# A change to a kernel

A Trainium2 kernel in raw Bass. Each change is traced through the code before it is run; then its result is given, and at the end why.

## The inputs

From the reference program:

~~~python
kernel_name = 'mk_xattn_ffn_d1_seqx_r4_0ca18f'
~~~

The reference program's inputs, by name, type and shape:

~~~text
x: float32 [16, 128, 1024]
ctx_4096: float32 [16, 128, 1024]
L0_xattn_Wq: float32 [512, 128]
L0_xattn_Wk: float32 [512, 128]
L0_xattn_Wv: float32 [512, 128]
L0_xattn_Wo: float32 [128, 512]
L0_xattn_bo: float32 [128]
L0_xattn_g: float32 [1, 128, 1]
L0_ffn_Wq: float32 [64, 1024]
L0_ffn_Wr: float32 [48, 64]
L0_ffn_aux_keys: float32 [256, 64]
L0_ffn_aux_values: float32 [256, 1024]
L0_ffn_Wvd: float32 [64, 1024]
L0_ffn_Wvu: float32 [1024, 64]
L0_ffn_Wu1: float32 [256, 1024]
L0_ffn_bu1: float32 [256]
L0_ffn_Wu2: float32 [1, 256]
L0_ffn_bu2: float32 [1]
L0_ffn_gate_w1: float32 []
L0_ffn_gate_bias: float32 []
L0_ffn_log_rel: float32 [256]
~~~

## The kernel

This version passes the check below. Parts that the changes do not touch are left out, as marked.

~~~python
import concourse.bass as bass
from concourse import mybir
from contextlib import ExitStack
F32 = mybir.dt.float32
F32R = mybir.dt.float32r
ALU = mybir.AluOpType
ACT = mybir.ActivationFunctionType
AX = mybir.AxisListType.X
P = 128
B = 16
C = 128
N = 1024
H, DH = 8, 64
HD = H * DH
T = HD // P
J = N // P
HALF = N // 2
PAIR = 2 * H
EARLY = 8
YB = 4
BY_VECTOR = 2
BLK = 32
QUAD = P // BLK
MOVED = 16 * QUAD * QUAD
LN_EPS = 1e-5
NORM_FLOOR = 1e-24
BOT, RDIM, NSLOT, TOPK, VB = 64, 48, 256, 8, 64
UH = N // 4
UQ = UH + BOT
NEG = -3.0e38
TAU_LOW, TAU_HIGH, EARLY_EXIT = 0.5, 2.0, 0.05
def wait(engine, sem, value):
    if value > 0:
        engine.wait_ge(sem, value)
def place(h):
    return (h % 2) * (H // 2) + h // 2
def attention_ffn_kernel(nc, x, ctx_rows, ctx_cols, WqT_raw, WkT_raw, Wv_rows, WoT_rows, bo_row, g_col, Wuq_cols,
# ... lines 38 to 40 left out
    with ctx:
        def sb(name, shape, dt=F32, scope=ctx):
            return scope.enter_context(nc.sbuf_tensor(name, shape, dt))
        def sem(name):
            return ctx.enter_context(nc.semaphore(name))
        X = sb("x_all", [P, B, N])
        ident = sb("ident", [P, P])
        ones = sb("ones", [P, P])
        half_neg = sb("half_neg", [P, B])
        mv2 = sb("mv2", [P, B, 2])
        rstd2 = sb("rstd2", [P, B, 1])
        nb2 = sb("nb2", [P, B, 1])
        VV = sb("VV", [P, NSLOT // P, P])
        scoreB = sb("scoreB", [P, 2 * NSLOT])
# ... lines 55 to 59 left out
        bo_bc = sb("bo_bc", [P, C])
        g_in = sb("g_in", [P, 1])
        gs = sb("gs", [P, 1])
# ... lines 63 to 65 left out
        nkm = sb("nkm", [P, T])
# ... lines 67 to 80 left out
        ctx_in = sb("ctx_in", [P, N], scope=att)
        ctx_hi = sb("ctx_hi", [P, 2, N], F32R, att)
        ctx_lo = sb("ctx_lo", [P, 2, N], F32R, att)
        WkT = [sb(f"WkT{s}", [P, HD], F32R, att) for s in ("_hi", "_lo")]
        ek = sb("ek", [P, 2, N], scope=att)
# ... lines 86 to 88 left out
        WqT = [sb(f"WqT{s}", [P, HD], F32R, att) for s in ("_hi", "_lo")]
# ... lines 90 to 92 left out
        U = sb("U", [P, H, C], scope=att)
# ... lines 94 to 96 left out
        WqT_in, WkT_in = stage[:, 0:HD], stage[:, HD:2 * HD]
        Wv_in = stage[:, 2 * HD:3 * HD].rearrange("p (t c) -> p t c", t=T)
        WoT_in = stage[:, 3 * HD:4 * HD].rearrange("p (t c) -> p t c", t=T)
        stage2 = X[:, B - 4:, :].rearrange("p b n -> p (b n)")
        valuesT = stage2[:, 0:2 * N].rearrange("p (j s) -> p j s", j=J)
        WvdT = stage2[:, 2 * N:2 * N + HD].rearrange("p (j d) -> p j d", j=J)
        keysT = stage2[0:BOT, 2 * N + HD:2 * N + HD + NSLOT]
        WrT = stage2[0:BOT, 3 * N:3 * N + RDIM]
        Wr_in = stage2[0:RDIM, 3 * N + 64:3 * N + 64 + BOT]
        rkT = stage2[0:RDIM, 3 * N + 256:3 * N + 256 + NSLOT]
        ffn = ExitStack()
        Wuq_in = sb("Wuq_in", [P, J, UQ], scope=ffn)
        WuqT = [sb(f"WuqT{s}", [P, J, UQ], F32R, ffn) for s in ("_hi", "_lo")]
        q_rows = sb("q_rows", [P, B, P], scope=ffn)
        hbuf = sb("hbuf", [P, 2, N], scope=ffn)
        bu1 = sb("bu1", [P, UH], scope=ffn)
        hT = [sb(f"hT{s}", [P, 2, J, C], F32R, ffn) for s in ("_hi", "_lo")]
        Wu2 = sb("Wu2", [P, UH], scope=ffn)
        units = sb("units", [P, 2, UH], scope=ffn)
# ... lines 116 to 122 stand in the diff
        half3 = sb("half3", [P, 3], scope=ffn)
        varh = sb("varh", [P, B], scope=ffn)
        logv = sb("logv", [P, B], scope=ffn)
        logsum = sb("logsum", [P, 1], scope=ffn)
        logmean = sb("logmean", [P, 1], scope=ffn)
        logrec = sb("logrec", [P, 1], scope=ffn)
        normv = sb("normv", [P, B], scope=ffn)
# ... lines 130 to 140 left out
        zT = sb("zT", [P, 2, C], F32R, ffn)
# ... lines 142 to 144 left out
        ffn.close()
# ... lines 146 to 148 left out
        q_slot = ps("q_slot", [P, N])
        k_slot = ps("k_slot", [P, N])
        turn = ps("turn", [P, N])
# ... lines 152 to 157 stand in the diff
            return 4 * (b - B - 1) + i
        small = [gm[:, :], ob[:, :]]
        w_psum = turn[:, 0:NSLOT]
# ... lines 161 to 170 stand in the diff
        x_in = [sem(f"x_in{k}") for k in range(2)]
        ctx_loaded = sem("ctx_loaded")
        ctxT_in = [sem(f"ctxT_in{k}") for k in range(2)]
        wuq_in = sem("wuq_in")
        ffn_in = sem("ffn_in")
        wvu_in = sem("wvu_in")
        out_stored = [sem(f"out_stored{k}") for k in range(YB)]
        consts = sem("consts")
        k_weights = sem("k_weights")
        q_weights = sem("q_weights")
        gs_done = sem("gs_done")
        u_prod = sem("u_prod")
        u_done = sem("u_done")
        vv_prod = sem("vv_prod")
        vv_copied = sem("vv_copied")
        rk_prod = sem("rk_prod")
        rk_copied = sem("rk_copied")
        b1_prod = sem("b1_prod")
        score_ready = sem("score_ready")
        score_zeros = sem("score_zeros")
# ... lines 191 to 198 left out
        ctx_hi_done = sem("ctx_hi_done")
        ctx_lo_done = sem("ctx_lo_done")
        k_prod = sem("k_prod")
        k_max = sem("k_max")
        k_exp = sem("k_exp")
        k_T = sem("k_T")
        k_moved = [sem(f"k_moved{k}") for k in range(2)]
# ... lines 206 to 222 left out
        bo_halved = sem("bo_halved")
# ... lines 224 to 235 left out
        wuq_hi = sem("wuq_hi")
        wuq_lo = sem("wuq_lo")
        query_ones = sem("query_ones")
        half3_done = sem("half3_done")
        varh_step = sem("varh_step")
# ... lines 241 to 252 left out
        rows_T = sem("rows_T")
        query_done = sem("query_done")
# ... lines 255 to 261 left out
        scores = sem("scores")
# ... lines 263 to 265 left out
        logits_ready = sem("logits_ready")
# ... lines 267 to 272 left out
        wvu_hi = sem("wvu_hi")
# ... lines 274 to 281 left out
        PERIODS = B + 3
        TABLES, FFN_DMAS = 5, 5
        def has(b):
            return 0 <= b < B
        @block.sync
        def _(sp):
# ... lines 288 to 296 left out
            def move_k(b, half):
                sp.wait_ge(k_T, 4 * b + 2 * half + 2)
                wait(sp, g_prod, 2 * (b - 1) + half + 1)
                for q in range(QUAD):
                    for a in range(QUAD):
                        sp.dma_start(ekT[q * BLK:(q + 1) * BLK, 2 * half:2 * half + 2, a, :],
                                     kt[a * BLK:(a + 1) * BLK, 2 * half:2 * half + 2,
                                        q * J * BLK:(q + 1) * J * BLK]).then_inc(k_moved[half], 16)
# ... lines 305 to 328 stand in the diff
                move_k(b, 0)
                if b >= 2:
# ... lines 331 to 334 left out
            for half in range(2):
# ... lines 336 to 355 left out
            for k in range(YB):
                sp.wait_ge(out_stored[k], 16 * (B // YB + (k >= YB - BY_VECTOR)))
        @block.tensor
        def _(pe):
            def product(dst, lhs, rhs):
                nc.tensor.matmul(dst, lhs[0], rhs[0], start=True, stop=False)
                nc.tensor.matmul(dst, lhs[1], rhs[0], start=False, stop=False)
# ... lines 363 to 372 stand in the diff
                pe.wait_ge(x_split, b + 1)
                wait(pe, q_sub, 4 * b + i)
                for n in range(2):
                    rows = slice((2 * i + n) * P, (2 * i + n + 1) * P)
                    last = product(q_slot[:, n * HALF:(n + 1) * HALF],
                                   [xn_hi[:, b % 2, rows], xn_lo[:, b % 2, rows]], [w[:, :] for w in WqT])
                last.then_inc(q_prod, 1)
            def q_turn(b, i):
                pe.wait_ge(q_mul, 4 * b + i + 1)
                for t in range(T):
                    for n in range(2):
                        last = nc.tensor.transpose(turn[:, (2 * t + n) * P:(2 * t + n + 1) * P],
                                                   qs_sb[:, i % 2, n * HALF + t * P:n * HALF + (t + 1) * P],
                                                   ident[:, :])
                last.then_inc(q_T, 1)
            def g_part(b, half, js):
                if js[0] == 0:
# ... lines 390 to 397 stand in the diff
                    last = nc.tensor.matmul(gm[:, cols], ctxT[:, b % 2, j, :], ekT[:, 2 * half:2 * half + 2, :, j * BLK:(j + 1) * BLK],
                                            start=(j == 0), stop=(j == J - 1))
                if js[-1] == J - 1:
                    last.then_inc(g_prod, 1)
            def m_product(b):
                pe.wait_ge(g_copied, b + 1)
                for h in range(H):
                    r = DH * (h % 2)
                    last = nc.tensor.matmul(gm[r:r + DH, (h // 2) * C:(h // 2 + 1) * C],
                                            g_sb[:, h * DH:(h + 1) * DH], U[:, place(h), :], start=True, stop=True)
                last.then_inc(m_prod, 1)
            def o_pair(b, i):
                pe.wait_ge(q_copied, 4 * b + i + 1)
# ... lines 411 to 417 stand in the diff
                    for t in range(T):
                        last = nc.tensor.matmul(ob[:, (j % 4) * C:(j % 4 + 1) * C],
                                                q_hd[:, t, j * P:(j + 1) * P], mt_sb[:, b % 2, t, :],
                                                start=(t == 0), stop=(t == T - 1))
                last.then_inc(o_prod, 1)
            def o_turn(b):
                pe.wait_ge(o_scaled, b + 1)
                for j in range(J):
                    last = nc.tensor.transpose(turn[:, j * P:(j + 1) * P], o_sb[:, b % 2, j, :], ident[:, :])
                last.then_inc(o_T, 1)
            def head_products():
# ... lines 429 to 435 stand in the diff
                pe.wait_ge(table_in, 16 * TABLES)
                for s in range(NSLOT // P):
                    for j in range(J):
# ... lines 439 to 448 stand in the diff
                wait(pe, hT_lo_done, b - 1)
                for j in range(J):
                    last = nc.tensor.transpose(slot[k][:, j * P:(j + 1) * P], hbuf[:, k, j * P:(j + 1) * P],
                                               ident[:, :])
                last.then_inc(h_T, 1)
            def hidden_products(b, k):
# ... lines 455 to 460 left out
                for j in range(J):
                    for n, (a, c) in enumerate(((0, 0), (1, 0), (0, 1))):
                        last = nc.tensor.matmul(dst[:, 0:UQ], hT[a][:, k, j, :], WuqT[c][:, j, :],
                                                start=(j == 0 and n == 0), stop=(j == J - 1 and n == 2))
                last.then_inc(units_prod, 1)
# ... lines 466 to 472 stand in the diff
                nc.tensor.matmul(score_psum(b), query[:, b, :], scoreB[:, :], start=True, stop=True).then_inc(scores, 1)
            def hidden_step(b):
                if b == EARLY + 5:
                    pe.wait_ge(logsum_done, 1)
                    pe.wait_ge(query_done, 2 * (b - EARLY - 1))
# ... lines 478 to 482 left out
                if b < B:
                    if b == 0:
                        pe.wait_ge(mt_copied, 2 * B)
                        pe.wait_ge(wuq_hi, 1)
# ... lines 487 to 493 stand in the diff
                        pe.wait_ge(o_copied, 2 * B)
# ... lines 495 to 507 stand in the diff
            def take_turn(user, b, i=0):
                if used:
# ... lines 510 to 516 stand in the diff
                for i in range(4):
# ... lines 518 to 538 stand in the diff
                        take_turn(o_turn, e)
# ... lines 540 to 550 stand in the diff
                        h_transpose(0, 0)
                    if early_step(b, i) >= 0:
                        hidden_step(early_step(b, i))
            for b in range(EARLY, B + 1):
                hidden_step(b)
# ... lines 556 to 562 left out
            def z_product(b, k):
                pe.wait_ge(wT_copied, b + 1)
                wait(pe, z_split, b)
                for s in range(NSLOT // P):
                    last = nc.tensor.matmul(z_psum, VV[:, s, :], wT[:, k, s, :], start=(s == 0),
                                            stop=(s == NSLOT // P - 1))
                last.then_inc(z_prod, 1)
            def f_product(b, k):
# ... lines 571 to 573 left out
                wait(pe, f_scaled, b - 1)
# ... lines 575 to 582 stand in the diff
            pe.wait_ge(query_done, B)
# ... lines 584 to 591 stand in the diff
                    w_transpose(i - 1, (i - 1) % 2)
# ... lines 593 to 595 left out
        def _(act):
# ... lines 597 to 600 left out
            def x_layernorm(b):
                act.wait_ge(x_rstd, b + 1)
                act.wait_ge(x_nb, b + 1)
                wait(act, x_split, b)
                wait(act, l2_sum, b - 2)
                nc.scalar.activation(xn[:, :], X[:, b, :], ACT.Identity, bias=nb[:, :],
                                     scale=rstd[:, :]).then_inc(x_norm, 1)
            def x_high(b):
                act.wait_ge(x_norm, b + 1)
                wait(act, q_prod, 4 * (b - 1))
                nc.scalar.copy(xn_hi[:, b % 2, :], xn[:, :]).then_inc(x_hi, 1)
            def k_exponential(b, i):
# ... lines 613 to 619 stand in the diff
                wait(act, m_prod, b)
                nc.scalar.copy(g_sb[:, :], gm[:, :]).then_inc(g_copied, 1)
            def q_exponential(b, i):
                act.wait_ge(q_sub, 4 * b + i + 1)
                nc.scalar.activation(qs_sb[:, i % 2, :], qs_sb[:, i % 2, :], ACT.Exp).then_inc(q_exp, 1)
# ... lines 625 to 652 left out
            def unit_sum(b, k):
                act.wait_ge(gelu_weighted, b + 1)
                nc.scalar.activation(units[:, k, :], units[:, k, :], ACT.Identity,
                                     accum_out=learned[:, b, :]).then_inc(learned_done, 1)
            def hidden_step(b):
# ... lines 658 to 663 left out
                if has(b - 1):
# ... lines 665 to 676 stand in the diff
                act.wait_ge(come, 16)
# ... lines 678 to 683 stand in the diff
                    if i == 0 and has(e):
# ... lines 685 to 687 left out
                    qb, qi = (p, i - 1) if i else (o, 3)
                    if has(qb):
                        q_exponential(qb, qi)
# ... lines 691 to 693 left out
                        ctx_high(b + 1)
# ... lines 695 to 713 stand in the diff
                    if b == B and i == 3:
                        for half in range(2):
                            act.wait_ge(k_moved[half], MOVED * B)
                        h_scale(0, 0)
                        h_scale(1, 1)
                    if early_step(b, i) >= 0:
                        hidden_step(early_step(b, i))
# ... lines 721 to 735 left out
            def f_scale(b, k):
# ... lines 737 to 739 left out
                nc.scalar.mul(y_out[:, b % YB, :], slot[k][:, :], oscale[:, b, :]).then_inc(f_scaled, 1)
            for i in range(1, B + 2 + BY_VECTOR):
# ... lines 742 to 747 stand in the diff
                                         scale=0.5).then_inc(gate_tanh, 1)
                if i == 2:
                    act.wait_ge(gate_arg, 1)
                    nc.scalar.activation(gb[:, :], ga[:, :], ACT.Tanh, bias=half3[:, 2:3],
                                         scale=half3[:, 1:2]).then_inc(gate_tanh, 1)
# ... lines 753 to 759 left out
        def _(pool):
            def ctx_low(b):
                pool.wait_ge(ctx_hi_done, b + 1)
                nc.gpsimd.tensor_tensor(ctx_lo[:, b % 2, :], ctx_in[:, :], ctx_hi[:, b % 2, :].bitcast(F32),
                                        ALU.subtract).then_inc(ctx_lo_done, 1)
            def rstd_pow(b):
                pool.wait_ge(x_mv, b + 1)
                wait(pool, x_norm, b)
                wait(pool, x_nb, b)
                nc.gpsimd.tensor_scalar(ve[:, :], mv1[:, 1:2], LN_EPS, None, ALU.add).then_inc(x_ve, 1)
                pool.wait_ge(x_ve, b + 1)
                nc.gpsimd.tensor_tensor(rstd[:, :], ve[:, :], half_neg[:, 0:1], ALU.pow).then_inc(x_rstd, 1)
            def x_low(b):
                pool.wait_ge(x_hi, b + 1)
                nc.gpsimd.tensor_tensor(xn_lo[:, b % 2, :], xn[:, :], xn_hi[:, b % 2, :].bitcast(F32),
                                        ALU.subtract).then_inc(x_split, 1)
# ... lines 776 to 788 left out
            def rstd2_pow(b):
# ... lines 790 to 792 left out
                nc.gpsimd.tensor_tensor(rstd2[:, b, :], ve2[:, :], half_neg[:, 0:1], ALU.pow).then_inc(rstd2_done, 1)
# ... lines 794 to 797 left out
            nc.gpsimd.memset(ones[:, :], 1.0).then_inc(consts, 1)
# ... lines 799 to 820 stand in the diff
                            pool.wait_ge(k_moved[half], MOVED * B)
                        nc.gpsimd.memset(q_rows[:, :, BOT:P], 1.0).then_inc(query_ones, 1)
                    if early_step(b, i) >= 0:
                        hidden_sum(early_step(b, i))
            rstd2_pow(B - 1)
            for b in range(EARLY, B):
# ... lines 827 to 833 stand in the diff
                pool.wait_ge(y_done, b + 1)
# ... lines 835 to 837 left out
        def _(dve):
            V = nc.vector
            def x_statistics(b):
                dve.wait_ge(x_in[b % 2], 16 * (b // 2 + 1))
                for s in range(2):
                    V.bn_stats(st1[:, 6 * s:6 * s + 6], X[:, b, s * HALF:(s + 1) * HALF]).then_inc(x_stats, 1)
                dve.wait_ge(x_stats, 2 * (b + 1))
                wait(dve, x_nb, b)
                wait(dve, x_rstd, b)
                V.bn_aggr(mv1[:, :], st1[:, :]).then_inc(x_mv, 1)
            def x_bias(b):
                dve.wait_ge(x_rstd, b + 1)
                wait(dve, x_norm, b)
                V.scalar_tensor_tensor(nb[:, :], mv1[:, 0:1], -1.0, rstd[:, :], ALU.mult,
# ... lines 852 to 858 stand in the diff
                V.transpose(kt[:, i, :], ek[:, i % 2, :]).then_inc(k_T, 1)
            def k_scale(b):
                dve.wait_ge(k_exp, 4 * (b + 1))
                V.reciprocal(krec[:, :], ksum[:, b % 2, :]).then_inc(krec_done, 1)
                dve.wait_ge(krec_done, b + 1)
                wait(dve, mt_copied, 2 * b)
                V.tensor_scalar_mul(kscale[:, :], krec[:, :], float(DH) ** -0.5).then_inc(kscale_done, 1)
            def mt_scale(b):
                dve.wait_ge(m_prod, b + 1)
                dve.wait_ge(kscale_done, b + 1)
                dve.wait_ge(bo_halved, 1)
                wait(dve, o_prod, 4 * (b - 1))
                V.scalar_tensor_tensor(mt_sb[:, b % 2, 0, :], gm[:, 0:C], kscale[:, 0:1], bo_bc[:, :], ALU.mult,
                                       ALU.add).then_inc(mt_copied, 1)
                V.tensor_tensor(mt_sb[:, b % 2, 1:T, :], gm[:, C:].rearrange("p (t c) -> p t c", c=C),
                                kscale[:, 1:T].unsqueeze(2).broadcast_to([P, T - 1, C]),
                                ALU.mult).then_inc(mt_copied, 1)
# ... lines 876 to 885 left out
            def q_reciprocal(b, i):
                n = 4 * b + i
                dve.wait_ge(q_exp, n + 1)
                wait(dve, q_rec, n)
                V.tensor_reduce(qsum[:, :], qs_sb[:, i % 2, :].rearrange("p (m d) -> p m d", d=DH), AX,
                                ALU.add).then_inc(q_sum, 1)
                dve.wait_ge(q_sum, n + 1)
                wait(dve, q_mul, n - 1)
                V.reciprocal(qrec[:, i % 2, :], qsum[:, :]).then_inc(q_rec, 1)
            def norm_sum(b):
                dve.wait_ge(o_squared, b + 1)
                wait(dve, rn_pow, b)
                V.tensor_reduce(l2[:, :], sq_sb, AX, ALU.add).then_inc(l2_sum, 1)
            def residual(b):
                dve.wait_ge(o_T, b + 1)
                V.scalar_tensor_tensor(X[:, b, :], turn[:, :], gs[:, :], X[:, b, :], ALU.mult,
                                       ALU.add).then_inc(x1_done, 1)
            def statistics(b):
                dve.wait_ge(x1_done, b + 1)
                wait(dve, mv2_done, b)
                for s in range(2):
                    V.bn_stats(st2[:, 6 * s:6 * s + 6], X[:, b, s * HALF:(s + 1) * HALF]).then_inc(stats2, 1)
                dve.wait_ge(stats2, 2 * (b + 1))
                V.bn_aggr(mv2[:, b, :], st2[:, :]).then_inc(mv2_done, 1)
            def scale_bias(b):
                dve.wait_ge(rstd2_done, b + 1)
                dve.wait_ge(mv2_done, b + 1)
                V.scalar_tensor_tensor(nb2[:, b, :], mv2[:, b, 0:1], -1.0, rstd2[:, b, :], ALU.mult,
                                       ALU.mult).then_inc(nb2_done, 1)
            def hT_low(b, k):
                dve.wait_ge(hT_hi_done, b + 1)
                wait(dve, units_prod, b - 1)
                V.tensor_tensor(hT[1][:, k, :, :], slot[k][:, :].rearrange("p (j c) -> p j c", j=J),
                                hT[0][:, k, :, :].bitcast(F32), ALU.subtract).then_inc(hT_lo_done, 1)
            def unit_bias(b, k):
                dve.wait_ge(units_prod, b + 1)
                wait(dve, learned_done, b - 1)
                V.tensor_tensor(units[:, k, :], unit_psum(b)[:, 0:UH], bu1[:, :], ALU.add).then_inc(units_biased, 1)
            def query_rows(b):
# ... lines 925 to 1016 stand in the diff
                dve.wait_ge(normv_step, 1)
                V.reciprocal(logrec[:, :], logmean[:, :]).then_inc(normv_step, 1)
                dve.wait_ge(normv_step, 2)
                V.tensor_scalar(varh[:, :], logv[:, :], logrec[:, :], 0.5, ALU.mult, ALU.mult).then_inc(normv_step, 1)
                dve.wait_ge(normv_step, 3)
                V.tensor_scalar_add(normv[:, :], varh[:, :], 1.25).then_inc(normv_step, 1)
# ... lines 1023 to 1065 left out
            def finish(b, k):
# ... lines 1067 to 1069 left out
                wait(dve, out_stored[b % YB], 16 * (b // YB))
                for half in range(2):
# ... lines 1072 to 1088 stand in the diff
                if i == 2:
                    gate_value()
# ... lines 1091 to 1118 left out
        "Wvd_cols": tiles(a["L0_ffn_Wvd"].T),
        "values_cols": tiles(a["L0_ffn_aux_values"].T),
# ... lines 1121 to 1144 left out
~~~

## The check

Each version is built for the chip and then run in the instruction-level simulator with its race detector on. The run must end, and the outputs must be finite and agree with the reference within bounds. A version can fail by a data race, a semaphore race, a deadlock, NaN or inf, wrong values, a read of memory that it has not written, or a refusal by the build. The simulator fills memory that was never written with NaN and refuses most reads of bytes that still belong to an earlier tile. The race detector takes semaphore waits and drains, with what follows from them, as order. Queue order serves between TensorE's matmuls and transposes, except in the row-tile case below; on another engine it does not order a compute instruction's write after an earlier compute instruction's read, whatever the distance. It also counts as data races, when nothing orders them, two engines on one PSUM bank and 32-partition quadrant, reads included; two matmuls from different row tiles of one tiling mode into one bank and quadrant; and two Pool instructions in which different Q7 cores both read or both write the same 16 partitions, the cores being counted from each operand's start partition. A wait on an engine's compute instruction covers its earlier compute instructions. Most reads of SBUF or PSUM bytes last written under another tensor's name are refused, padding included.

## Change 1, to the kernel above

~~~diff
--- before.py
+++ after.py
@@ -116,7 +116,7 @@
         query = sb("query", [P, B, C], scope=ffn)
         WvuT_in = sb("WvuT_in", [P, N], scope=ffn)
         WvuT_hi = sb("WvuT_hi", [P, N], F32R, ffn)
-        WvuT_lo = sb("WvuT_lo", [VB, N], F32R, ffn)
+        WvuT_lo = sb("WvuT_lo", [P, N], F32R, ffn)
         bu2 = sb("bu2", [P, 1], scope=ffn)
         gate_w = sb("gate_w", [P, 1], scope=ffn)
         gate_b = sb("gate_b", [P, 1], scope=ffn)
@@ -152,6 +152,8 @@
         gm = ps("gm", [P, HALF])
         ob = ps("ob", [P, HALF])
         slot = [k_slot, q_slot]
+        def k_psum(b, i):
+            return q_slot if b == 0 and i % 2 else k_slot
         def unit_psum(b):
             return gm if b < EARLY else turn[:, b % 2 * HALF:(b % 2 + 1) * HALF]
         def early_step(b, i):
@@ -161,10 +163,17 @@
         z_psum = turn[:, HALF:HALF + C]
         def score_psum(b):
             return k_slot[:, b * HALF:(b + 1) * HALF] if b < 2 else small[b % 2]
+        def query_psum(b):
+            return q_slot[:, b % 2 * HALF:b % 2 * HALF + P] if b >= B - 2 else small[b % 2][:, 0:P]
+        def queries(b):
+            if b == B:
+                return range(B - 2, B)
+            return range(2 * (b - EARLY - 1), 2 * (b - EARLY))
         logtotal_psum = gm[:, HALF - 1:HALF]
         k_weights_in = sem("k_weights_in")
         q_weights_in = sem("q_weights_in")
         head_weights_in = sem("head_weights_in")
+        ident_in = sem("ident_in")
         side_in = sem("side_in")
         table_in = sem("table_in")
         log_rel_in = sem("log_rel_in")
@@ -305,24 +314,16 @@
             sp.dma_start(WkT_in, WkT_raw).then_inc(k_weights_in, 16)
             load_ctx(0)
             load_x(0)
-            sp.dma_start(ident[:, :], identity).then_inc(side_in, 16)
             sp.dma_start(WqT_in, WqT_raw).then_inc(q_weights_in, 16)
             sp.dma_start(Wv_in, Wv_rows).then_inc(head_weights_in, 16)
             sp.dma_start(WoT_in, WoT_rows).then_inc(head_weights_in, 16)
-            sp.dma_start(bo_bc[:, :], bo_row.broadcast_to([P, C])).then_inc(side_in, 16)
-            sp.dma_start(g_in[:, :], g_col).then_inc(side_in, 16)
             load_ctxT(0)
             load_ctx(1)
             load_x(1)
-            sp.dma_start(valuesT, values_cols).then_inc(table_in, 16)
-            sp.dma_start(WvdT, Wvd_cols).then_inc(table_in, 16)
-            sp.dma_start(keysT, keysT_raw).then_inc(table_in, 16)
-            sp.dma_start(WrT, WrT_raw).then_inc(table_in, 16)
-            sp.dma_start(Wr_in, Wr_raw).then_inc(table_in, 16)
+            sp.dma_start(ident[:, :], identity).then_inc(ident_in, 16)
+            sp.dma_start(bo_bc[:, :], bo_row.broadcast_to([P, C])).then_inc(side_in, 16)
+            sp.dma_start(g_in[:, :], g_col).then_inc(side_in, 16)
             load_ctxT(1)
-            sp.wait_ge(score_zeros, 1)
-            for n in range(2):
-                sp.dma_start(scoreB[BOT:BOT + 1, n * NSLOT:(n + 1) * NSLOT], log_rel_row).then_inc(log_rel_in, 16)
             for b in range(B):
                 if 2 <= b + 1 < B:
                     load_x(b + 1)
@@ -363,10 +364,10 @@
                 return nc.tensor.matmul(dst, lhs[0], rhs[1], start=False, stop=True)
             def k_tile(b, i):
                 pe.wait_ge(ctx_lo_done, b + 1)
-                wait(pe, k_exp, 4 * b + i)
+                wait(pe, k_exp, 4 * b + i - (b == 0))
                 for n in range(2):
                     cols = slice(n * HALF, (n + 1) * HALF)
-                    last = product(k_slot[:, cols], [w[:, i * P:(i + 1) * P] for w in WkT],
+                    last = product(k_psum(b, i)[:, cols], [w[:, i * P:(i + 1) * P] for w in WkT],
                                    [ctx_hi[:, b % 2, cols], ctx_lo[:, b % 2, cols]])
                 last.then_inc(k_prod, 1)
             def q_pair(b, i):
@@ -390,8 +391,6 @@
                     pe.wait_ge(k_moved[half], MOVED * (b + 1))
                     if half == 0:
                         pe.wait_ge(ctxT_in[b % 2], 16 * (b // 2 + 1))
-                        if b == 0:
-                            pe.wait_ge(score_ready, 2)
                         wait(pe, mt_copied, 2 * b)
                 cols = slice(half * 2 * P, (half + 1) * 2 * P)
                 for j in js:
@@ -411,7 +410,7 @@
                 if i == 0:
                     pe.wait_ge(mt_copied, 2 * (b + 1))
                     if b == 0:
-                        pe.wait_ge(vv_copied, 1)
+                        pe.wait_ge(score_ready, 2)
                 if i % 2 == 0:
                     wait(pe, o_copied, 2 * b + i // 2)
                 for j in (2 * i, 2 * i + 1):
@@ -429,7 +428,7 @@
                 pe.wait_ge(head_weights_in, 16 * 2)
                 for h in range(H):
                     r = DH * (h % 2)
-                    last = nc.tensor.matmul(q_slot[:, place(h) * C:(place(h) + 1) * C], Wv_in[r:r + DH, h // 2, :],
+                    last = nc.tensor.matmul(turn[:, place(h) * C:(place(h) + 1) * C], Wv_in[r:r + DH, h // 2, :],
                                             WoT_in[r:r + DH, h // 2, :], start=True, stop=True)
                 last.then_inc(u_prod, 1)
             def value_products():
@@ -439,10 +438,11 @@
                         last = nc.tensor.matmul(ob[:, s * VB:(s + 1) * VB], valuesT[:, j, s * P:(s + 1) * P],
                                                 WvdT[:, j, :], start=(j == 0), stop=(j == J - 1))
                 last.then_inc(vv_prod, 1)
-                nc.tensor.matmul(gm[0:RDIM, 0:NSLOT], WrT, keysT, start=True, stop=True).then_inc(rk_prod, 1)
+                nc.tensor.matmul(ob[0:RDIM, NSLOT:2 * NSLOT], WrT, keysT, start=True, stop=True).then_inc(rk_prod, 1)
             def score_product():
+                pe.wait_ge(vv_copied, 1)
                 pe.wait_ge(rk_copied, 1)
-                nc.tensor.matmul(gm[0:BOT, 0:NSLOT], Wr_in, rkT, start=True, stop=True).then_inc(b1_prod, 1)
+                nc.tensor.matmul(ob[0:BOT, 0:NSLOT], Wr_in, rkT, start=True, stop=True).then_inc(b1_prod, 1)
             def h_transpose(b, k):
                 pe.wait_ge(h_done, b + 1)
                 wait(pe, hT_hi_done, b - 1)
@@ -466,7 +466,7 @@
             def query_transpose(b, k):
                 pe.wait_ge(rows_copied, max(b, EARLY - 1) + 1)
                 wait(pe, query_done, b - 1)
-                nc.tensor.transpose(small[k][:, 0:P], q_rows[:, b, :], ident[:, :]).then_inc(rows_T, 1)
+                nc.tensor.transpose(query_psum(b), q_rows[:, b, :], ident[:, :]).then_inc(rows_T, 1)
             def score(b):
                 pe.wait_ge(query_done, b + 1)
                 wait(pe, logits_ready, b - 1)
@@ -487,7 +487,8 @@
                         pe.wait_ge(wuq_lo, 1)
                     if b == EARLY:
                         pe.wait_ge(x1_done, B)
-                    hidden_products(b, b % 2)
+                    if b < B - 1:
+                        hidden_products(b, b % 2)
                 if b > EARLY:
                     if b == EARLY + 1:
                         pe.wait_ge(units_biased, EARLY)
@@ -495,13 +496,16 @@
                         pe.wait_ge(query_ones, 1)
                     if b == EARLY + 5:
                         pe.wait_ge(normv_step, 1)
-                    for n in (2 * (b - EARLY - 1), 2 * (b - EARLY - 1) + 1):
+                    for n in queries(b):
                         query_transpose(n, n % 2)
+                if b == B - 2:
+                    pe.wait_ge(log_rel_in, 16 * 2)
+                    for n in range(2):
+                        score(n)
                 if b == B - 1:
-                    pe.wait_ge(log_rel_in, 16 * 2)
-                    pe.wait_ge(score_ready, 2)
-                    pe.wait_ge(vv_copied, 1)
-                    for n in range(2):
+                    hidden_products(b, b % 2)
+                    pe.wait_ge(query_done, B - 2)
+                    for n in range(2, 4):
                         score(n)
             copies = {q_turn: (q_copied, 4), o_turn: (x1_done, 1)}
             used = []
@@ -510,7 +514,6 @@
                     before, n = used.pop()
                     pe.wait_ge(copies[before][0], n)
                 used.append((user, copies[user][1] * b + i + 1))
-            pe.wait_ge(side_in, 16 * 3)
             pe.wait_ge(k_weights, 2)
             for b in range(PERIODS):
                 p, o, e = b - 1, b - 2, b - 3
@@ -518,21 +521,28 @@
                     if has(b):
                         k_tile(b, i)
                     if has(p):
-                        if i == 0:
+                        if i == 0 and p > 0:
                             g_part(p, 0, range(0, 4))
-                        if i == 1:
+                        if i == 1 and p > 0:
                             g_part(p, 0, range(4, 8))
-                        if i == 2:
+                        if i == 2 and p > 0:
                             g_part(p, 1, range(0, 8))
                     qb, qi = (p, i - 2) if i >= 2 else (o, i + 2)
                     if has(qb):
+                        if qb == 0 and qi == 0:
+                            pe.wait_ge(u_done, 1)
+                            pe.wait_ge(ident_in, 16)
                         take_turn(q_turn, qb, qi)
                         q_turn(qb, qi)
                     if has(p):
                         if p == 0 and i == 0:
-                            pe.wait_ge(u_done, 1)
                             pe.wait_ge(q_weights, 2)
+                            pe.wait_ge(k_exp, 4)
                         q_pair(p, i)
+                        if p == 0 and i == 1:
+                            g_part(p, 0, range(0, 8))
+                        if p == 0 and i == 3:
+                            g_part(p, 1, range(0, 8))
                         if i == 3:
                             m_product(p)
                     if has(e) and i == 2:
@@ -540,11 +550,11 @@
                         o_turn(e)
                     if has(o):
                         o_pair(o, i)
-                    if b == 0 and i == 0:
+                    if b == 0 and i == 3:
                         head_products()
-                    if b == 0 and i == 2:
+                    if b == 1 and i == 2:
                         value_products()
-                    if b == 0 and i == 3:
+                    if b == 1 and i == 3:
                         score_product()
                     if b == B and i == 3:
                         pe.wait_ge(k_exp, 4 * B)
@@ -575,8 +585,7 @@
                 for n in range(2):
                     cols = slice(n * HALF, (n + 1) * HALF)
                     nc.tensor.matmul(slot[k][:, cols], zT[:, k, :], WvuT_hi[:, cols], start=True, stop=False)
-                    last = nc.tensor.matmul(slot[k][:, cols], zT[0:VB, k, :], WvuT_lo[:, cols], start=False,
-                                            stop=True)
+                    last = nc.tensor.matmul(slot[k][:, cols], zT[:, k, :], WvuT_lo[:, cols], start=False, stop=True)
                 last.then_inc(f_prod, 1)
             pe.wait_ge(units_biased, B)
             pe.wait_ge(rows_copied, B)
@@ -584,8 +593,8 @@
             pe.wait_ge(wvu_hi, 1)
             pe.wait_ge(wvu_lo, 1)
             for i in range(1, B + 3):
-                if 2 <= i < B:
-                    score(i)
+                if 4 <= i + 1 < B:
+                    score(i + 1)
                 if has(i - 2):
                     z_product(i - 2, i % 2)
                 if has(i - 1):
@@ -613,7 +622,7 @@
                 act.wait_ge(k_max, 4 * b + i + 1)
                 wait(act, k_T, 4 * b + i - 1)
                 wait(act, krec_done, b - 1)
-                nc.scalar.activation(ek[:, i % 2, :], k_slot[:, :], ACT.Exp, bias=nkm[:, i:i + 1],
+                nc.scalar.activation(ek[:, i % 2, :], k_psum(b, i)[:, :], ACT.Exp, bias=nkm[:, i:i + 1],
                                      accum_out=ksum[:, b % 2, i:i + 1]).then_inc(k_exp, 1)
             def g_copy(b):
                 act.wait_ge(g_prod, 2 * (b + 1))
@@ -665,12 +674,10 @@
                     unit_gelu(b - 1, (b - 1) % 2)
                 if b + 2 < B:
                     h_scale(b + 2, b % 2)
-                if b == EARLY + 2:
+                if b == EARLY + 3:
                     act.wait_ge(varh_step, 2)
                     nc.scalar.activation(logv[:, :], varh[:, :], ACT.Ln, bias=ones[:, 0:1]).then_inc(logv_done, 1)
-                    act.wait_ge(wvu_in, 16)
-                    nc.scalar.copy(WvuT_hi[:, :], WvuT_in[:, :]).then_inc(wvu_hi, 1)
-                if has(b - 1):
+                if 0 < b < B:
                     unit_sum(b - 1, (b - 1) % 2)
             for weights, raw, come, done in ((WkT, WkT_in, k_weights_in, k_weights),
                                              (WqT, WqT_in, q_weights_in, q_weights)):
@@ -678,6 +685,8 @@
                 nc.scalar.copy(weights[0][:, :], raw).then_inc(done, 1)
                 if weights is WkT:
                     ctx_high(0)
+            x_layernorm(0)
+            x_high(0)
             for b in range(PERIODS):
                 p, o, e = b - 1, b - 2, b - 3
                 for i in range(4):
@@ -695,19 +704,36 @@
                     qb, qi = (p, i - 2) if i >= 2 else (o, i + 2)
                     if has(qb):
                         if qb == 0 and qi == 0:
-                            act.wait_ge(u_done, 1)
                             act.wait_ge(k_weights, 2)
                             act.wait_ge(q_weights, 2)
                         q_copy(qb, qi)
                     if i == 0 and has(e):
                         o_square(e)
-                    if i == 1 and has(b):
+                    if i == 1 and 0 < b < B:
                         x_layernorm(b)
                     if i == 2:
-                        if has(p):
+                        if has(p) and p > 0:
                             g_copy(p)
-                        if has(b):
+                        if 0 < b < B:
                             x_high(b)
+                    if b == 1 and i == 0:
+                        act.wait_ge(u_prod, 1)
+                        nc.scalar.copy(U[:, :, :].rearrange("p h c -> p (h c)"), turn[:, :]).then_inc(u_done, 1)
+                    if b == 1 and i == 3:
+                        g_copy(0)
+                        act.wait_ge(vv_prod, 1)
+                        nc.scalar.copy(VV[:, :, :].rearrange("p s (r d) -> p s r d", d=VB),
+                                       ob[:, 0:2 * VB].rearrange("p (s d) -> p s d", d=VB).unsqueeze(2).broadcast_to(
+                                           [P, NSLOT // P, P // VB, VB])).then_inc(vv_copied, 1)
+                        act.wait_ge(rk_prod, 1)
+                        nc.scalar.copy(rkT, ob[0:RDIM, NSLOT:2 * NSLOT]).then_inc(rk_copied, 1)
+                        act.wait_ge(score_zeros, 1)
+                        nc.scalar.mul(scoreB[0:BOT, NSLOT:2 * NSLOT], keysT,
+                                      float(BOT) ** -0.5).then_inc(score_ready, 1)
+                    if b == 2 and i == 0:
+                        act.wait_ge(b1_prod, 1)
+                        nc.scalar.mul(scoreB[0:BOT, 0:NSLOT], ob[0:BOT, 0:NSLOT],
+                                      float(RDIM) ** -0.5).then_inc(score_ready, 1)
                     if b == B and i == 2:
                         act.wait_ge(wuq_in, 16)
                         nc.scalar.copy(WuqT[0][:, :, :], Wuq_in[:, :, :]).then_inc(wuq_hi, 1)
@@ -742,6 +768,7 @@
                 if has(i - 1):
                     softmax_exp(i - 1, (i - 1) % 2)
                 if i == 1:
+                    unit_sum(B - 1, (B - 1) % 2)
                     act.wait_ge(learned_done, B)
                     act.wait_ge(half3_done, 1)
                     nc.scalar.activation(ga[:, :], learned[:, :, 0], ACT.Tanh, bias=half3[:, 0:1],
@@ -799,22 +826,31 @@
             pool.wait_ge(consts, 2)
             nc.gpsimd.memset(scoreB[BOT:P, :], 0.0).then_inc(score_zeros, 1)
             pool.wait_ge(score_zeros, 1)
-            ctx_low(0)
+            rstd_pow(0)
+            x_low(0)
+            ctx_low(1)
+            nc.gpsimd.dma_start(valuesT, values_cols).then_inc(table_in, 16)
+            nc.gpsimd.dma_start(WvdT, Wvd_cols).then_inc(table_in, 16)
+            nc.gpsimd.dma_start(keysT, keysT_raw).then_inc(table_in, 16)
+            nc.gpsimd.dma_start(WrT, WrT_raw).then_inc(table_in, 16)
+            nc.gpsimd.dma_start(Wr_in, Wr_raw).then_inc(table_in, 16)
+            for n in range(2):
+                nc.gpsimd.dma_start(scoreB[BOT:BOT + 1, n * NSLOT:(n + 1) * NSLOT], log_rel_row).then_inc(log_rel_in, 16)
             for b in range(PERIODS):
                 p, o, e = b - 1, b - 2, b - 3
                 for i in range(4):
                     qb, qi = (p, i - 1) if i else (o, 3)
                     if has(qb):
                         q_scale(qb, qi)
-                    if i == 0 and has(b):
+                    if i == 0 and 0 < b < B:
                         rstd_pow(b)
                     if i == 0 and has(e - 1):
                         rstd2_pow(e - 1)
-                    if i == 1 and has(b + 1):
+                    if i == 1 and b > 0 and has(b + 1):
                         ctx_low(b + 1)
                     if i == 1 and has(e):
                         norm_scale(e)
-                    if i == 3 and has(b):
+                    if i == 3 and 0 < b < B:
                         x_low(b)
                     if b == B and i == 3:
                         for half in range(2):
@@ -827,7 +863,7 @@
                 hidden_sum(b)
                 if b == EARLY + 2:
                     pool.wait_ge(wvu_hi, 1)
-                    nc.gpsimd.tensor_tensor(WvuT_lo[:, :], WvuT_in[0:VB, :], WvuT_hi[0:VB, :].bitcast(F32),
+                    nc.gpsimd.tensor_tensor(WvuT_lo[:, :], WvuT_in[:, :], WvuT_hi[:, :].bitcast(F32),
                                             ALU.subtract).then_inc(wvu_lo, 1)
             for b in range(B - BY_VECTOR):
                 pool.wait_ge(f_scaled, b + 1)
@@ -852,7 +888,7 @@
                                        ALU.mult).then_inc(x_nb, 1)
             def k_maximum(b, i):
                 dve.wait_ge(k_prod, 4 * b + i + 1)
-                V.tensor_reduce(nkm[:, i:i + 1], k_slot[:, :], AX, ALU.max, negate=True).then_inc(k_max, 1)
+                V.tensor_reduce(nkm[:, i:i + 1], k_psum(b, i)[:, :], AX, ALU.max, negate=True).then_inc(k_max, 1)
             def k_turn(b, i):
                 dve.wait_ge(k_exp, 4 * b + i + 1)
                 wait(dve, k_moved[i // 2], MOVED * b)
@@ -925,92 +961,10 @@
                 V.tensor_copy(q_rows[:, b, 0:BOT], unit_psum(b)[:, UH:UQ]).then_inc(rows_copied, 1)
             def query_copy(b, k):
                 dve.wait_ge(rows_T, b + 1)
-                V.tensor_copy(query[:, b, :], small[k][:, 0:P]).then_inc(query_done, 1)
+                V.tensor_copy(query[:, b, :], query_psum(b)).then_inc(query_done, 1)
             def unit_weights(b, k):
                 dve.wait_ge(gelu_done, b + 1)
                 V.tensor_tensor(units[:, k, :], units[:, k, :], Wu2[:, :], ALU.mult).then_inc(gelu_weighted, 1)
-            def hidden_step(b):
-                if b == 0:
-                    dve.wait_ge(ffn_in, 16 * FFN_DMAS)
-                    for half in range(2):
-                        dve.wait_ge(k_moved[half], MOVED * B)
-                    hT_low(0, 0)
-                if b + 1 < B:
-                    hT_low(b + 1, (b + 1) % 2)
-                if has(b - 1):
-                    unit_weights(b - 1, (b - 1) % 2)
-                if b < B:
-                    unit_bias(b, b % 2)
-                    query_rows(b)
-                if b > EARLY:
-                    for n in (2 * (b - EARLY - 1), 2 * (b - EARLY - 1) + 1):
-                        query_copy(n, n % 2)
-            for weights, raw, done in ((WkT, WkT_in, k_weights), (WqT, WqT_in, q_weights)):
-                dve.wait_ge(done, 1)
-                V.tensor_tensor(weights[1][:, :], raw, weights[0][:, :].bitcast(F32), ALU.subtract).then_inc(done, 1)
-            for b in range(PERIODS):
-                p, o, e = b - 1, b - 2, b - 3
-                for i in range(4):
-                    kb, ki = (b, i - 1) if i else (p, 3)
-                    if has(kb):
-                        k_turn(kb, ki)
-                    if has(b):
-                        k_maximum(b, i)
-                    qb, qi = (p, i - 1) if i else (o, 3)
-                    if has(qb):
-                        q_reciprocal(qb, qi)
-                    if i == 0 and has(b):
-                        x_statistics(b)
-                    if i == 1:
-                        if has(p):
-                            k_scale(p)
-                        if has(e):
-                            norm_sum(e)
-                        if has(b):
-                            x_bias(b)
-                        if has(e - 1):
-                            scale_bias(e - 1)
-                    if has(p):
-                        q_shift(p, i)
-                    if i == 2 and has(e):
-                        residual(e)
-                    if i == 3 and has(e):
-                        statistics(e)
-                    if i == 3 and has(p):
-                        mt_scale(p)
-                    if b == 0 and i == 0:
-                        dve.wait_ge(side_in, 16 * 3)
-                        V.tensor_scalar_mul(bo_bc[:, :], bo_bc[:, :], 0.5).then_inc(bo_halved, 1)
-                        V.tensor_scalar_mul(gs[:, :], g_in[:, :], float(C) ** 0.5).then_inc(gs_done, 1)
-                        dve.wait_ge(gs_done, 1)
-                        dve.wait_ge(u_prod, 1)
-                        V.tensor_copy(U[:, :, :].rearrange("p h c -> p (h c)"), q_slot[:, :]).then_inc(u_done, 1)
-                    if b == 0 and i == 2:
-                        dve.wait_ge(vv_prod, 1)
-                        V.tensor_copy(VV[:, :, :].rearrange("p s (r d) -> p s r d", d=VB),
-                                      ob[:, 0:2 * VB].rearrange("p (s d) -> p s d", d=VB).unsqueeze(2).broadcast_to(
-                                          [P, NSLOT // P, P // VB, VB])).then_inc(vv_copied, 1)
-                        dve.wait_ge(rk_prod, 1)
-                        V.tensor_copy(rkT, gm[0:RDIM, 0:NSLOT]).then_inc(rk_copied, 1)
-                        V.tensor_scalar_mul(scoreB[0:BOT, NSLOT:2 * NSLOT], keysT,
-                                            float(BOT) ** -0.5).then_inc(score_ready, 1)
-                    if b == 0 and i == 3:
-                        dve.wait_ge(b1_prod, 1)
-                        V.tensor_scalar_mul(scoreB[0:BOT, 0:NSLOT], gm[0:BOT, 0:NSLOT],
-                                            float(RDIM) ** -0.5).then_inc(score_ready, 1)
-                    if b == B and i == 3:
-                        dve.wait_ge(wuq_hi, 1)
-                        V.tensor_tensor(WuqT[1][:, :, :], Wuq_in[:, :, :], WuqT[0][:, :, :].bitcast(F32),
-                                        ALU.subtract).then_inc(wuq_lo, 1)
-                    if early_step(b, i) >= 0:
-                        hidden_step(early_step(b, i))
-            scale_bias(B - 1)
-            for n, src in enumerate((bu2, gate_w, gate_b)):
-                last = V.tensor_scalar_mul(half3[:, n:n + 1], src[:, :], 0.5)
-            last.then_inc(half3_done, 1)
-            V.tensor_tensor(varh[:, :], mv2[:, :, 1], rstd2[:, :, 0], ALU.mult).then_inc(varh_step, 1)
-            dve.wait_ge(varh_step, 1)
-            V.tensor_tensor(varh[:, :], varh[:, :], rstd2[:, :, 0], ALU.mult).then_inc(varh_step, 1)
             def log_mean():
                 dve.wait_ge(logtotal, 1)
                 V.tensor_scalar(logmean[:, :], logtotal_psum, 1.0 / (B * C), 1e-6, ALU.mult, ALU.add).then_inc(normv_step, 1)
@@ -1072,17 +1026,97 @@
                     cols = slice(half * HALF, (half + 1) * HALF)
                     V.scalar_tensor_tensor(y_out[:, b % YB, cols], slot[k][:, cols], oscale[:, b, :], X[:, b, cols],
                                            ALU.mult, ALU.add).then_inc(y_last, 1)
+            def hidden_step(b):
+                if b == 0:
+                    dve.wait_ge(ffn_in, 16 * FFN_DMAS)
+                    for half in range(2):
+                        dve.wait_ge(k_moved[half], MOVED * B)
+                    hT_low(0, 0)
+                if b + 1 < B:
+                    hT_low(b + 1, (b + 1) % 2)
+                if b == B - 1:
+                    top(0, 0)
+                    for n in queries(b):
+                        query_copy(n, n % 2)
+                if b == B:
+                    top(1, 1)
+                if has(b - 1):
+                    unit_weights(b - 1, (b - 1) % 2)
+                if b < B:
+                    unit_bias(b, b % 2)
+                    query_rows(b)
+                if b > EARLY and b != B - 1:
+                    for n in queries(b):
+                        query_copy(n, n % 2)
+            def weights_low(weights, raw, done):
+                dve.wait_ge(done, 1)
+                V.tensor_tensor(weights[1][:, :], raw, weights[0][:, :].bitcast(F32), ALU.subtract).then_inc(done, 1)
+            weights_low(WkT, WkT_in, k_weights)
+            dve.wait_ge(ctx_hi_done, 1)
+            V.tensor_tensor(ctx_lo[:, 0, :], ctx_in[:, :], ctx_hi[:, 0, :].bitcast(F32),
+                            ALU.subtract).then_inc(ctx_lo_done, 1)
+            x_statistics(0)
+            weights_low(WqT, WqT_in, q_weights)
+            x_bias(0)
+            for b in range(PERIODS):
+                p, o, e = b - 1, b - 2, b - 3
+                for i in range(4):
+                    kb, ki = (b, i - 1) if i else (p, 3)
+                    if has(kb):
+                        k_turn(kb, ki)
+                    if has(b):
+                        k_maximum(b, i)
+                    qb, qi = (p, i - 1) if i else (o, 3)
+                    if has(qb):
+                        q_reciprocal(qb, qi)
+                    if i == 0 and 0 < b < B:
+                        x_statistics(b)
+                    if i == 1:
+                        if has(p):
+                            k_scale(p)
+                        if has(e):
+                            norm_sum(e)
+                        if 0 < b < B:
+                            x_bias(b)
+                        if has(e - 1):
+                            scale_bias(e - 1)
+                    if has(p):
+                        q_shift(p, i)
+                    if i == 2 and has(e):
+                        residual(e)
+                    if i == 3 and has(e):
+                        statistics(e)
+                    if i == 3 and has(p):
+                        mt_scale(p)
+                    if b == 0 and i == 3:
+                        dve.wait_ge(side_in, 16 * 2)
+                        V.tensor_scalar_mul(bo_bc[:, :], bo_bc[:, :], 0.5).then_inc(bo_halved, 1)
+                        V.tensor_scalar_mul(gs[:, :], g_in[:, :], float(C) ** 0.5).then_inc(gs_done, 1)
+                    if b == B and i == 3:
+                        dve.wait_ge(wuq_hi, 1)
+                        V.tensor_tensor(WuqT[1][:, :, :], Wuq_in[:, :, :], WuqT[0][:, :, :].bitcast(F32),
+                                        ALU.subtract).then_inc(wuq_lo, 1)
+                    if early_step(b, i) >= 0:
+                        hidden_step(early_step(b, i))
+            scale_bias(B - 1)
+            for n, src in enumerate((bu2, gate_w, gate_b)):
+                last = V.tensor_scalar_mul(half3[:, n:n + 1], src[:, :], 0.5)
+            last.then_inc(half3_done, 1)
+            V.tensor_tensor(varh[:, :], mv2[:, :, 1], rstd2[:, :, 0], ALU.mult).then_inc(varh_step, 1)
+            dve.wait_ge(varh_step, 1)
+            V.tensor_tensor(varh[:, :], varh[:, :], rstd2[:, :, 0], ALU.mult).then_inc(varh_step, 1)
             for b in range(EARLY, B + 1):
+                if b == EARLY + 1:
+                    dve.wait_ge(wvu_in, 16)
+                    V.tensor_copy(WvuT_hi[:, :], WvuT_in[:, :]).then_inc(wvu_hi, 1)
                 if b == EARLY + 4:
                     dve.wait_ge(logv_done, 1)
                     V.reduce_sum(logsum[:, :], logv[:, :], AX).then_inc(logsum_done, 1)
                 if b == EARLY + 5:
                     log_mean()
-                if b == B:
-                    top(0, 0)
                 hidden_step(b)
             for i in range(1, B + 2):
-                if i < B:
+                if 2 <= i < B:
                     top(i, i % 2)
                 if i == 1:
                     gate_argument()
~~~

### Trace

1. The diff, hunk by hunk.
   - `WvuT_lo` goes from `[VB, N]` to `[P, N]`.
   - `k_psum` puts batch 0's odd tiles in `q_slot`. `query_psum`, `queries` and `ident_in` are added.
   - SP drops the table and log_rel loads, which move to the Pool queue. `ident` gets its own semaphore, so `side_in` counts 2.
   - PE: `k_tile` waits one less at b=0. `head_products` writes `turn`; the rk and b1 products write `ob`. `g_part(0)` runs at b=1, i=1 and i=3. The `score_ready` wait moves to `o_pair(0,0)`. Scores 0-1 go to step 14, 2-3 to step 15, and the rest run one ahead.
   - ACT: batch-0 layernorm goes first. ACT takes the U, VV, rkT and scoreB evacuations. Ln moves to step 11; `unit_sum(15)` moves to the tail.
   - Pool: batch-0 work goes first and `WvuT_lo` is full height.
   - DVE: `ctx_lo[0]` and batch-0 statistics come first; `top(0)` and `top(1)` move into steps 15 and 16; DVE also writes `WvuT_hi`.

2. Space and values of `WvuT_lo`. An SBUF tensor reserves its bytes on all 128 partitions already, so growth is 0. `WvuT_hi` reads all 128 rows of `WvuT_in`, so rows 64-127 are loaded. VV repeats its 64 columns twice, which suggests zT stacks a high and a low part; the new rows then add only a low-by-low term. The zT writer is left out.

3. Start-up order. ACT does WkT high, `ctx_high(0)`, WqT high, then `x_layernorm(0)`, which needs `x_rstd` and `x_nb` at 1. DVE does WkT low, ctx_lo[0], `x_statistics(0)`, WqT low (ACT has given `q_weights` 1), then `x_bias(0)`, which waits for Pool's `rstd_pow(0)`. Pool needs only `x_mv` 1. `x_low(0)` follows `x_high(0)`. Pool's `ctx_low(1)` waits for `ctx_high(1)`, which ACT reaches in b=0. No cycle appears.

4. `ctx_lo_done` now has two incrementing engines. Could Pool's increment meet `k_tile(0)`'s wait for 1? Pool first passes `pool.wait_ge(x_mv, b + 1)`, and DVE's bn_aggr comes after DVE's ctx_lo[0] subtraction. The DVE increment is therefore always first.

5. `k_psum`. Tile 1 writes `q_slot` with wait value 0, tile 2 writes `k_slot` after `k_exp` 1, tile 3 writes `q_slot` after 2, and `k_tile(1,0)` waits 4. Each exp has waited for its `k_max`, so both readers are covered. `q_pair(0,0)` has `pe.wait_ge(k_exp, 4)`.

6. `head_products` in `turn`: h even gives columns 0-511 from rows 0-63, h odd gives columns 512-1023 from rows 64-127. The two row tiles have separate banks. ACT copies after `u_prod`; the next writer `q_turn(0,0)` at b=1, i=2 has `pe.wait_ge(u_done, 1)`, which also covers `m_product(0)`'s read of U.

7. The rk product in `ob` shares a bank with the value products. PE issues it straight after the matmul that increments `vv_prod`, and ACT's VV copy names only `vv_prod` before reading `ob`. Is that a bank race in quadrants 0 and 1? ACT runs `g_copy(0)` first, whose wait is `g_prod` 2. PE gives the second `g_prod` in `g_part(0, 1)` at b=1, i=3, after `value_products()` at i=2. The Trainium skill's tensor engine page says matmuls start and complete in program order, so this wait covers the rk matmul.

8. b1 product: PE waits `vv_copied` and `rk_copied`, both set after ACT's last read of those `ob` parts. ACT reads b1 at b=2, i=0 after `b1_prod`; `o_pair(0,0)` waits `score_ready` 2 before overwriting. Before that ACT needs `q_copy(0,2)`, whose `q_turn(0,2)` precedes `o_pair(0,0)` on PE. No cycle. The rk start flag clears written-bits, not the finished VV data.

9. `g_part(0)` and `m_product(0)`: ACT's `g_copy(0)` at i=3 follows `q_copy(0,1)`, whose transpose PE issued earlier in i=3. `m_product(0)` then proceeds and DVE's `mt_scale(0)` ends b=1. `bo_halved` comes from b=0, i=3 with `side_in` 32, two DMAs.

10. Removed waits. `gs_done` has no printed wait: `residual(0)` reads gs at b=3. The chain is gs write, later DVE `mt_copied`, PE's wait for it in `o_pair`, then `o_T`, waited by DVE; ordered. `ident` is first used by `q_turn(0,0)` after `ident_in` 16. The table tensors lie in X batches 12-15: PE waits for all 80, and ACT reads keysT after `rk_prod`. Later x loads follow SP's `g_prod` waits in `move_k`, and PE's `g_part` of batch 2 onward follows its `score_ready` wait. `load_x` itself is left out.

11. log_rel DMAs write row 64 of scoreB after Pool's wait on `score_zeros`. ACT writes rows 0-63 only. PE waits `log_rel_in` 32 at step 14.

12. Step 14: `hidden_products(14)` precedes `score(0)` and `score(1)`. Its printed operand hT[..][:, 0] comes from `k_slot`; its waits are left out but it must follow both hT parts. The last transpose, batch 15, is in `q_slot`. So `k_slot` is free.

13. Step 15: PE transposes 12 and 13 into `gm` and `ob`, runs `hidden_products(15)`, waits `query_done` 14, then score(2) (`logits_ready` 1) and score(3) (2). DVE does `top(0)`, copies 12 and 13, `unit_bias(15)`, then at step 16 `top(1)`. score(3) is released by `top(1)`, which needs only scores 2 from step 14 among PE results visible. Step 16 transposes 14 and 15 go to separate banks of `q_slot`, after batch 15's products. All 16 queries are covered: 0-1 at step 9, 10-11 at 14, 12-13 at 15, 14-15 at 16.

14. Could `top(1)` wait for ACT's `softmax_exp(0)`? The body is left out. ACT's step 16 no longer contains `unit_sum(15)`, so ACT reaches the tail without `unit_weights(15)`; then `unit_sum(15)` follows with DVE free. `unit_bias(15)` needs `learned_done` 14, given at ACT step 14.

15. Tail: PE i=3 gives score(4), i=14 gives score(15); each waits `logits_ready` i, from DVE's `top(i-1)` one iteration earlier. Ln at ACT step 11 precedes DVE's wait at step 12. `WvuT_hi` is made by DVE at step 9, and Pool waits at step 10. That DVE write follows `residual(B-1)`, whose `o_T` wait covers PE's attention reads.

16. New operands: ACT reads PSUM and writes SBUF, VV's view has three free dimensions, and Pool touches only SBUF. All are legal.

17. Weighing: no printed line yields a fault. The riskiest access is ACT's VV read of `ob` beside the rk matmul, closed by `act.wait_ge(g_prod, 2 * (b + 1))` in `g_copy(0)`. The remaining doubt is in the omitted `top` body and SP's late loads. The forecast is a pass.

Verdict before the run: it passes the check (chance of passing: 82 in 100).

### Result

The version passed the check. It also gave the right result on a Trainium2 chip.

## Why change 1 passed

A near version failed with a data race:

~~~text
PsumBankConflict: PSUM bank conflict (core 0): PE WRITE(gm) and the earlier DVE READ(gm) both use PSUM bank 6, partitions 0-31, and nothing orders them: the earlier instruction is DVE instruction #703 and engine PE is only synchronized with DVE instructions through #702.
Prior Instruction I-8362 : DVE TensorCopy wait:S[rows_T]>=13 out=[dt.float32@query_set+1536:[[2048, 128], [1, 128]]] in=[dt.float32@gm_set:[[512, 128], [1, 128]]]  update:S[query_done]++1
[cut]
~~~

From that version to this one:

~~~diff
--- before.py
+++ after.py
@@ -505,4 +505,5 @@
                 if b == B - 1:
                     hidden_products(b, b % 2)
+                    pe.wait_ge(query_done, B - 2)
                     for n in range(2, 4):
                         score(n)
~~~

The easiest place to break was the pair of early scores in step 15 (`b == B - 1`). There PE transposes queries 12 and 13 into `small[0]` (`gm`) and `small[1]` (`ob`), and DVE copies them out. `score(2)` and `score(3)` then write those same two banks, since `score_psum` gives `small[b % 2]` from b = 2.

The waits inside `score(2)` are `query_done` 3 and `logits_ready` 1. Neither covers the copy of query 12, which makes `query_done` 13. The line that does is `pe.wait_ge(query_done, B - 2)`, value 14. It is met only after both copies, and it stands before both scores.

The near version lacks only that line. Its message names a PE write of `gm` against a DVE TensorCopy that waits for `rows_T` 13 and writes `query_set+1536`. As 12 × 128 = 1536, this is `query_copy(12)`, and the next PE write of `gm` after the transpose of query 12 is `score(2)`. PE was synchronized with DVE only through #702, one short of #703.

The rule is in the PSUM page of the Trainium skill and in the check: two engines on one bank and quadrant need an order, reads included. The wait cannot hang, because up to its copies of 12 and 13 DVE needs nothing that PE issues after this wait. Query 13 in `ob` has no such collision: `score(3)` waits for `logits_ready` 2, which DVE's `top(1)` gives after the copy of 13.

The trace in hindsight. Step 13 decided it, but only in part. It lists "waits `query_done` 14, then score(2)" between the copies of 12 and 13 and the scores, and never says that the scores overwrite the `gm` and `ob` banks being read. Step 17 names the VV read beside the rk matmul as the riskiest access instead; that closure through `g_prod` 2 holds too.



Steps 2, 10, 12, 13 and 14 lean on left-out code: the zT writer, `load_x`, the waits of `hidden_products`, and the bodies of `top` and `softmax_exp`. The clean run settles for the checker that these hide no race or deadlock, and the chip result was also right.

To carry over. When a matmul is moved earlier into a PSUM bank that also stages transposes, compare the wait before it with the count reached by the last copy out of that bank, not with the count that its own operand needs.
